# A change to a kernel

A Trainium2 kernel in raw Bass. Each change is traced through the code before it is run; then its result is given, and at the end why.

## The inputs

From the reference program:

~~~python
kernel_name = 'mk_conv_seq_d4_conv_nhwc512_r4_7338f1'
~~~

The reference program's inputs, by name, type and shape:

~~~text
x: float32 [8, 32, 32, 128]
L0_conv_gn_scale: float32 [128]
L0_conv_gn_bias: float32 [128]
L0_conv_w_qkv: float32 [128, 384]
L0_conv_w_out: float32 [128, 128]
L0_conv_b_out: float32 [128]
L1_conv_t: float32 [8]
L1_conv_gn_scale: float32 [128]
L1_conv_gn_bias: float32 [128]
L1_conv_w_qkv: float32 [128, 384]
L1_conv_b_qkv: float32 [384]
L1_conv_w_out: float32 [128, 128]
L1_conv_b_out: float32 [128]
L2_conv_ln_g: float32 [128]
L2_conv_ln_b: float32 [128]
L2_conv_Wq: float32 [128, 128]
L2_conv_bq: float32 [128]
L2_conv_Wk: float32 [128, 128]
L2_conv_bk: float32 [128]
L2_conv_Wv: float32 [128, 128]
L2_conv_bv: float32 [128]
L2_conv_Wp: float32 [128, 128]
L2_conv_bp: float32 [128]
L3_conv_gamma: float32 [128]
L3_conv_beta: float32 [128]
L3_conv_wq: float32 [128, 128]
L3_conv_bq: float32 [128]
L3_conv_wk: float32 [128, 128]
L3_conv_bk: float32 [128]
L3_conv_wv: float32 [128, 128]
L3_conv_bv: float32 [128]
L3_conv_wp: float32 [128, 128]
L3_conv_bp: float32 [128]
~~~

## The kernel

This version passes the check below. Parts that the changes do not touch are left out, as marked.

~~~python
from contextlib import ExitStack
import numpy as np
import concourse.bass as bass
from concourse import mybir
P = 128
IMAGES, TOKENS, CHANNELS = 8, 1024, 128
HEADS, HD = 8, 16
GROUP = 4
KT = TOKENS // P
HALF = TOKENS // 2
QT = KT // 2
LAYERS_WITH_HEADS = 2
HEAD_STAGES = [(0, 0), (0, 1)] + [s for i in range(IMAGES - 2) for s in ((1, i), (0, i + 2))] + [(1, 6), (1, 7)]
FULL_STAGES = [(2, 0), (2, 1)] + [s for i in range(IMAGES - 2) for s in ((3, i), (2, i + 2))] + [(3, 6), (3, 7)]
FULLS_AFTER = {4: 1, 6: 2, 8: 2, 10: 2, 12: 2, 14: 2, 15: 5}
ROUNDS_OF_STAGE = 4
STAGE_SLOTS = KT * ROUNDS_OF_STAGE
ROUNDS = ROUNDS_OF_STAGE * len(HEAD_STAGES)
SLOTS = KT * ROUNDS
TILES = GROUP * KT
PROB_RING = 3
WORK_BANKS = 3
SUMS = 8
HEAD_SCALE = float(HD) ** -0.5
FULL_SCALE = float(CHANNELS) ** -0.5
GN_EPS, LN_EPS = 1e-5, 1e-3
Q_PART = [0, 0, 1]
K_PART = [0, 1, 0]
PARTS = 2
PARTS_RING = 3
STACK = HD * len(Q_PART)
SHIFT = 2
SHIFTS = 2 * SHIFT
ROWS = P // 2
HEAD_PAIRS = HEADS // 2
F32, F32R = mybir.dt.float32, mybir.dt.float32r
ALU = mybir.AluOpType
ACT = mybir.ActivationFunctionType
AX_X = mybir.AxisListType.X
GN_STEPS, LN_STEPS = 8, 8
NO_BANK = ("stats", "apply", "lnstats0", "lnstats1", "lnapply0", "lnapply1")
SMALL = ("gn1", "gn2")
TAKEN_BY_ACT = ("in", "up", "back", "v")
PROJECTIONS = ("k0", "k1", "q0", "q1", "v0", "v1")
SPLIT = ("k0", "k1", "q0", "q1")
NORM = ("stats", "gn1", "gn2", "apply")
def half_of(name):
    return int(name[-1]) if name[-1] in "01" else 0
def kind_of(name):
    return name if name in ("gn1", "gn2") else name.rstrip("01")
class Plan:
    FIRST_TILES = 40
    def __init__(self):
        self.beats, self.head_beat, self.full_beat = [], {}, {}
        n = 0
        for g in range(len(HEAD_STAGES)):
            for s in range(STAGE_SLOTS):
                self.head_beat[g, s] = len(self.beats)
                self.beats.append(("head", STAGE_SLOTS * g + s))
            for _ in range(KT * FULLS_AFTER.get(g, 0)):
                self.full_beat[n] = len(self.beats)
                self.beats.append(("full", n))
                n += 1
        self.full_tiles = n
        self.full_index = {s: k for k, s in enumerate(FULL_STAGES)}
        self.head_index = {s: g for g, s in enumerate(HEAD_STAGES)}
        self.extra, self.available = {}, {}
        self.place_chunks()
        self.tiles = self.place_tiles()
        self.shifted = set()
        self.order = self.first()
        for b in range(len(self.beats)):
            self.order += self.beat(b)
        m = self.full_tiles // 2 - 1
        self.order += self.full_values(2 * m + 1) + [("y", m)]
        self.place_remainders()
        self.count()
    def in_pairs(self, item):
        return item[0] in ("pair", "scores", "turn") or item[0] == "chunk" and item[1] not in NO_BANK + SMALL
    def place_remainders(self):
        for n in reversed(range(len(self.order))):
            if self.order[n][0] != "chunk" or self.order[n][1] not in SPLIT:
                continue
            at, uses = n + 1, 0
            while at < len(self.order) and self.order[at][0] not in ("tile", "write"):
                uses += self.in_pairs(self.order[at])
                if uses == 2:
                    break
                at += 1
            else:
                at += at < len(self.order) and self.order[at][0] == "tile"
            self.order.insert(at, ("rest", *self.order[n][1:]))
    def put(self, beat, *items):
        self.extra.setdefault(beat, []).extend(items)
    def h(self, g, slot):
        return self.head_beat[g, 0] + slot
    def f(self, k, t):
        return self.full_beat[KT * k] + t
    def chain(self, beat, layer, image, names):
        for n in names:
            for m in n.split("+"):
                self.put(beat, ("chunk", m, layer, image))
            beat += 1
        return beat
    def project(self, beat, layer, image, names):
        end = self.chain(beat, layer, image, names)
        if layer < LAYERS_WITH_HEADS:
            g = self.head_index[layer, image]
            at = {}
            for n in names:
                for m in n.split("+"):
                    at[m] = beat
                beat += 1
            for c, n in enumerate(SPLIT):
                self.put(at[n] + 1, ("write", g, c))
                if c % 2:
                    self.put(at[n] + 2, ("read", g, n[0]))
            self.available[g] = at["q1"]
        return end
    def place_chunks(self):
        h, f, put = self.h, self.f, self.put
        one = list(PROJECTIONS)
        two = ["k0+k1+q0+q1", "v0+v1"]
        ln = ["up", "lnstats0", "lnstats1", "lnapply0", "lnapply1", "back"]
        ln_fast = ["up", "lnstats0+lnstats1", "lnapply0+lnapply1", "back"]
        last = IMAGES - 1
        for i in range(IMAGES):
            g0, g1 = self.head_index[0, i], self.head_index[1, i]
            k2, k3 = self.full_index[2, i], self.full_index[3, i]
            if i == 1:
                self.project(h(0, 1), 0, i, one)
            if i >= 2:
                at = h(g0 - 2, {2: 16, 3: 23, 4: 18}.get(i, 14))
                put(at - 3, ("load", i))
                at = self.chain(at, 0, i, ["in", "stats", "gn1", "gn2"])
                self.chain(at + (1 if i == 4 else 0), 0, i, ["apply"])
                self.project(h(g0 - 1, 1), 0, i, one)
            self.chain(h(g0, 28), 0, i, ["out0"])
            self.chain(h(g0 + 1, 4), 0, i, ["out1"])
            late = i in (0, last)
            self.chain(h(g0 + 1, 5 if i == 0 else 7), 1, i, NORM)
            if late:
                self.project(h(g1 - 1, 9 if i == 0 else 11), 1, i, one)
            elif g1 - 2 in FULLS_AFTER:
                self.project(h(g1 - 1, 0) - KT * FULLS_AFTER[g1 - 2] + 3, 1, i, ["k0", "k1", "q0", "q1", "v0+v1"])
            else:
                self.project(h(g1 - 1, 1), 1, i, one)
            self.chain(h(g1, 28), 1, i, ["out0"])
            if i == 0:
                self.chain(h(g1 + 1, 4), 1, i, ["out1"])
            else:
                put(h(g1, 31) + 1, ("chunk", "out1", 1, i))
            if i < 2:
                end = self.chain(h(2 * i + 3, 6 if i == 0 else 1), 2, i, ln)
                self.project(end + 1, 2, i, one)
            elif i < last:
                self.chain(f(k2 - 1, 1), 2, i, ln_fast)
                self.project(h(2 * i + 3, 1), 2, i, one)
            else:
                self.project(self.chain(f(k2 - 1, 1), 2, i, ln_fast), 2, i, two)
            up = ["up", *NORM]
            if i < last - 2:
                at = h(2 * i + 6, 1 if 2 * i + 6 == 14 else 13)
                self.project(self.chain(at, 3, i, up), 3, i, one)
            elif i == last - 2:
                self.project(self.chain(h(15, 13), 3, i, up), 3, i, one)
            else:
                self.project(self.chain(f(k3 - 1, 1), 3, i, ["up", "stats", "gn1+gn2", "apply"]), 3, i, two)
    def place_tiles(self):
        ready = [0] * len(HEAD_STAGES)
        for g, b in self.available.items():
            slots = self.STACK_SLOTS
            while slots > 0:
                slots -= 1 if self.beats[b][0] == "head" else 2
                b += 1
            ready[g] = b
        tiles = [(r, n) for r in range(ROUNDS) for n in range(TILES)]
        ends = len(self.beats)
        time, most, least = [0.0], [self.FIRST_TILES], [self.FIRST_TILES]
        for b, (kind, _) in enumerate(self.beats):
            time.append(time[-1] + (1.0 if kind == "head" else self.FULL_BEAT_WEIGHT))
            most.append(TILES * ROUNDS_OF_STAGE * sum(r <= b for r in ready))
            least.append(0)
        for r in range(1, ROUNDS):
            due, slots = self.head_beat[r // ROUNDS_OF_STAGE, KT * (r % ROUNDS_OF_STAGE)], self.DUE_BEFORE
            while slots > 0 and due > 0:
                due -= 1
                slots -= 1.0 if self.beats[due][0] == "head" else self.FULL_BEAT_WEIGHT
            for b in range(max(due, ready[r // ROUNDS_OF_STAGE] + 5), ends + 1):
                least[b] = max(least[b], TILES * (r + 1))
        least = [min(low, high) for low, high in zip(least, most)]
        done, at = [float(self.FIRST_TILES)], 0
        while at < ends:
            low, high, low_at, high_at, to = -1.0, 1e9, at, at, at
            while to < ends and low <= high:
                to += 1
                span = time[to] - time[at]
                if (least[to] - done[at]) / span >= low:
                    if (least[to] - done[at]) / span > high:
                        to, slope = high_at, high
                        break
                    low, low_at = (least[to] - done[at]) / span, to
                if (most[to] - done[at]) / span <= high:
                    if (most[to] - done[at]) / span < low:
                        to, slope = low_at, low
                        break
                    high, high_at = (most[to] - done[at]) / span, to
            else:
                to, slope = low_at, low
            done += [done[at] + slope * (time[b] - time[at]) for b in range(at + 1, to + 1)]
            at = to
        counts = [int(d + 1e-6) for d in done]
        at = {b: tiles[counts[b]:counts[b + 1]] for b in range(ends)}
        at[-1] = tiles[:self.FIRST_TILES]
        return at
    STACK_SLOTS = 11
    FULL_BEAT_WEIGHT = 1.6
    DUE_BEFORE = 5
    def first(self):
        order = [("load", 0), ("constants",), ("load", 1), ("merge",)]
        for i in range(2):
            order += [("chunk", n, 0, i) for n in ("in", *NORM)]
            if i == 0:
                for n in PROJECTIONS:
                    order.append(("chunk", n, 0, i))
                    if n in SPLIT:
                        order.append(("write", i, SPLIT.index(n)))
                    if n in ("k1", "q1"):
                        order.append(("read", i, n[0]))
                order.append(("biases",))
        return order + sum(self.tiles_of(-1), [])
    def tiles_of(self, b):
        groups = []
        for r, n in self.tiles.get(b, []):
            groups.append([("tile", r, n)])
            if n == 3 and r > 0 and ("shift", r - 1) not in self.shifted:
                groups[-1].append(("shift", r - 1))
                self.shifted.add(groups[-1][-1])
        for r, n in self.tiles.get(b - 1, [])[-1:]:
            if n == TILES - 1 and ("shift", r) not in self.shifted:
                groups[:1] = [(groups[0] if groups else []) + [("shift", r)]]
                self.shifted.add(("shift", r))
        return groups
    PATTERNS = {0: "PCPV", 1: "TPCPV", 2: "TPCTPV", 3: "TPCTPTV", 4: "TPCTTPTV"}
    def beat(self, b):
        kind, n = self.beats[b]
        groups, extra = self.tiles_of(b), list(self.extra.get(b, []))
        kinds = [self.beats[a][0] if 0 <= a < len(self.beats) else None for a in range(b - 2, b + 3)]
        def take(count):
            taken = sum(groups[:count], [])
            del groups[:count]
            return taken
        if kind == "head":
            r, s = n // KT, n % KT
            first, second = kinds[1] == "full", kinds[0] == "full" and kinds[1] == "head"
            own = not first and not second
            pairs = [("pair", 2 * n), ("pair", 2 * n + 1)] if own else []
            values = []
            if first:
                values.append(("y", self.beats[b - 1][1] // 2))
            elif n > 0:
                values.append(("values", n - 1))
                if s == 0:
                    values.append(("outputs", r - 1))
            if s == 3 and r % 4 in (3, 0) and r > 0 and not self.follows_full(n - 3):
                values.append(("back", r - 1))
            order = []
            for step in self.PATTERNS[min(4, len(groups))]:
                if step == "P" and pairs:
                    order.append(pairs.pop(0))
                elif step == "T" and groups:
                    order += groups.pop(0)
                elif step == "V":
                    order += values
                elif step == "C":
                    order += extra
            order += sum(groups, [])
            if kinds[3] == "full":
                m = self.beats[b + 1][1]
                order += [("scores", m), ("values", n), ("outputs", r), ("scores", m + 1)]
                groups = self.tiles_of(b + 1)
                order += take(len(groups) - 2) + [("back", r)] + take(2)
            return order
        if kinds[1] == "head":
            groups = []
        m = n // 2
        order = [("turn", n)]
        if n % 2 and kinds[0] == "full":
            order.append(("y", m - 1))
        order += take(2)
        if kinds[4] == "full":
            order.append(("scores", n + 2))
        elif "head" in kinds[3:]:
            u = self.beats[b + (1 if kinds[3] == "head" else 2)][1]
            order.append(("pair", 2 * u + (1 if kinds[3] == "head" else 0)))
        if kinds[1] == "full":
            order += self.full_values(n - 1)
        order += take(len(groups)) + extra
        if kinds[3] == "head":
            u = self.beats[b + 2][1]
            order += self.full_values(n)[:QT // 2] + [("pair", 2 * u)]
            order += self.full_values(n)[QT // 2:] + [("pair", 2 * u + 1)]
        return order
    def full_values(self, n):
        return [("pv", n // 2, QT * (n % 2) + k) for k in range(QT)]
    def follows_full(self, u):
        b = self.head_beat[u // STAGE_SLOTS, u % STAGE_SLOTS]
        return b > 0 and self.beats[b - 1][0] == "full"
    def count(self):
        self.bank, self.before, held, n = {}, {}, {}, 0
        self.use, self.takes, self.chunks = {}, {}, []
        self.gn, self.ln, self.roots, self.tile_nth = {}, {}, {}, {}
        self.pairs_before, pairs_held = {}, {}
        self.probs_before, probs_held = {}, {}
        self.outs_before, outs_held = {}, None
        self.tmp_before, tmp_held = {}, None
        ring = 0
        self.half, self.rows_first, self.upper = {}, {}, {}
        for item in self.order:
            kind = item[0]
            if kind == "tile":
                self.tile_nth[item] = len(self.tile_nth)
                rows = item[2] % 2
            if kind == "pair":
                self.rows_first[item] = 1 - rows
            if kind in ("tile", "shift") or kind == "chunk" and item[1] in SMALL:
                bank = n % WORK_BANKS
                n += 1
                self.bank[item], self.before[item] = bank, held.get(bank)
                held[bank] = item
            elif self.in_pairs(item):
                self.half[item] = ring % 2
                ring += 1
                self.pairs_before[item] = pairs_held.get(self.half[item])
                pairs_held[self.half[item]] = item
            if kind == "shift" or kind == "chunk" and item[1] not in NO_BANK:
                self.use[item] = len(self.use)
            if kind == "chunk" and item[1] in SPLIT:
                self.upper[item[1:]] = len(self.upper)
            elif kind in ("shift", "rest") or kind == "chunk" and item[1] not in NO_BANK:
                taken = ("chunk", *item[1:]) if kind == "rest" else item
                self.takes[taken] = sum(self.taker(c) == self.taker(item) for c in self.takes)
            if kind == "chunk" and item[1] == "stats":
                self.gn[item[2:]] = len(self.gn)
            if kind == "chunk" and item[1] == "lnstats0":
                self.ln[item[2:]] = len(self.ln)
            if kind == "chunk" and item[1] in ("gn2", "lnstats1"):
                self.roots[item[2:]] = len(self.roots)
        phase = []
        first = {}
        for b, (kind, n) in enumerate(self.beats):
            if kind == "head":
                phase.append(n)
                if b + 1 == len(self.beats) or self.beats[b + 1][0] == "full":
                    for u in phase:
                        first[u] = phase[0]
                    phase = []
        self.prob = {u: (u - first[u] + 2) % PROB_RING for u in first}
        for b, (kind, n) in enumerate(self.beats):
            if kind == "head":
                at = self.prob[n]
                self.probs_before["exp", n] = probs_held.get(at)
                probs_held[at] = ("values", n)
            else:
                if n % 2 == 0:
                    at = 2 - n // 2 % 2
                    self.probs_before["turn", n // 2] = probs_held.get(at)
                    probs_held[at] = ("pv", n // 2)
                if self.beats[b - 1][0] == "head":
                    start, before = n, probs_held.get(0)
                self.probs_before["f_exp", n] = before if n - start < 2 else ("turned", n - 2)
                probs_held[0] = ("turned", n)
        for item in self.order:
            if item[0] == "values" and item[1] % KT == 0:
                self.outs_before["values", item[1] // KT], outs_held = outs_held, ("outputs", item[1] // KT)
            if item[0] == "pv" and item[2] == 0:
                self.outs_before["pv", item[1]], outs_held = outs_held, ("y", item[1])
        for item in self.order:
# ... lines 379 to 387 left out
    def taker(self, item):
        return "act" if item[0] == "chunk" and kind_of(item[1]) in TAKEN_BY_ACT else "dve"
def attention_blocks(nc, x, weights, vectors, averages, out):
    plan = Plan()
    with ExitStack() as ctx:
        def sb(name, shape, dt=F32):
            return ctx.enter_context(nc.sbuf_tensor(name, shape, dt))
        def psum(name, shape, dt=F32):
            return ctx.enter_context(nc.psum_tensor(name, shape, dt))
        def sem(name):
            return ctx.enter_context(nc.semaphore(name))
# ... lines 399 to 412 left out
        k_full = sb("k_full", [P, 2, PARTS, TOKENS], F32R)
# ... lines 414 to 448 left out
        def w_of(layer, n):
            return w[:, (3 * layer + n) * P:(3 * layer + n + 1) * P]
        def w_out(layer, g=0):
            n = 12 + (2 * layer + g if layer < 2 else 2 + layer)
            return w[:, n * P:(n + 1) * P]
        def vec_of(layer, n):
            return vec[:, 5 * layer + n:5 * layer + n + 1]
        pairs = psum("pairs", [P, 2, 2, HALF])
        outs = psum("outs", [P, HALF])
        work = psum("work", [P, WORK_BANKS, HALF])
        scratch = {n: nc.dram_tensor(f"{n}_scratch", [len(Q_PART), HD, 2, HEADS, HALF], F32, kind="Internal").ap()
# ... lines 460 to 481 left out
        upper_ready = sem("upper_ready")
# ... lines 483 to 505 left out
        y_stored = [sem("y0_stored"), sem("y1_stored")]
        def taken(*chunk):
            item = chunk if chunk[0] == "shift" else ("chunk", *chunk)
            return taken_by[plan.taker(item)], plan.takes[item] + 1
        def bank_of(item):
            if item in plan.bank:
                return work[:, plan.bank[item], :]
            both = pairs[:, plan.half[item], :, :]
            return both[:, 0, :] if item[0] == "chunk" and item[1][-1] in "01" else both.rearrange("p a k -> p (a k)")
        def tiles_of(half):
            return slice(QT * half, QT * (half + 1))
        def columns_of(half):
            return slice(HALF * half, HALF * (half + 1))
        def heads_of(r):
            return GROUP // 2 * (r // 2 % 2), r % 2, r // ROUNDS_OF_STAGE % 2
        def h_of(layer, i):
            return h1[:, i % 2, :] if layer == 1 else h[:, :]
        def normed_of(layer, i):
            return tmp_columns if layer == 3 else x0[:, i % 2, :]
        def loaded_image(i):
            return y2[:, 1, :, :] if i == 1 else tmp[:, :, :]
        def image_at(tensor, i):
            return tensor[i].rearrange("(p j) c -> p j c", j=KT)
        def full_stage(n):
            return (n // KT, *FULL_STAGES[n // KT])
        def parts_of(name, layer, i):
            if layer < LAYERS_WITH_HEADS:
                both = parts[:, (4 * plan.head_index[layer, i] + SPLIT.index(name)) % PARTS_RING, :, :]
            else:
                to = q_full if name[0] == "q" else k_full
                both = to[:, plan.full_index[layer, i] % 2, :, columns_of(half_of(name))]
            return both[:, 0, :], both[:, 1, :]
        def bias_of(name, layer):
            return qbias[:, layer:layer + 1] if name[0] == "q" else vec_of(layer, 3)
        def y_done(layer, i, pairs_of_tiles):
            return f_y, QT * plan.full_index[layer, i] + pairs_of_tiles
        def tmp_free(use):
            before = plan.tmp_before[use]
            if before is None:
                return None
            if before[0] == "load":
                return taken("in", 0, before[1])
            if before[0] == "ln":
                return taken("back", 2, before[1])
            return h_ready, plan.gn[3, before[1]] + 1
        with nc.Block() as block:
            @block.sync
            def _(sp):
                def load(i):
                    if i >= 2:
                        sp.wait_ge(*tmp_free(("load", i)))
                    sp.dma_start(loaded_image(i), image_at(x, i)).then_inc(image_loaded[i % 2], 16)
                def write(g, c):
                    n, half, at = SPLIT[c][0], half_of(SPLIT[c]), (4 * g + c) % PARTS_RING
                    sp.wait_ge(*taken(SPLIT[c], *HEAD_STAGES[g]))
                    if g > 0:
                        sp.wait_ge(stacked[n], 32 * g)
                    for b, part in enumerate(K_PART if n == "k" else Q_PART):
                        to = scratch[n][b, :, half, :, :].rearrange("r h t -> h r t")
                        sp.dma_start(to, parts[:, at, part, :].bitcast(F32)).then_inc(parts_out[at], 16)
                def read(g, n):
                    to, first = (ks, 0) if n == "k" else (qs, 2)
                    if g == 0:
                        sp.wait_ge(ones_ready if n == "k" else zeros_ready, 2)
                    if g >= 2:
                        sp.wait_ge(pair_full, 2 * STAGE_SLOTS * (g - 1))
                    for c in range(4 * g + first, 4 * g + first + 2):
                        sp.wait_ge(parts_out[c % PARTS_RING], 48 * (c // PARTS_RING + 1))
                    for half in range(2):
                        rows = to[ROWS * half:ROWS * half + STACK, g % 2, :, :, :].rearrange("r a m t -> r (a m) t")
                        heads = scratch[n].rearrange("b r a (m h) t -> h (b r) (a m) t", h=2)
                        sp.dma_start(rows.bitcast(F32), heads[half]).then_inc(stacked[n], 16)
                def shift(r):
                    first, a, i = heads_of(r)
                    sp.wait_ge(*taken("shift", r))
                    for half in range(2):
                        for j in range(SHIFT):
                            at = ROWS * (half + 1) - SHIFT + j
                            row = qs[at:at + 1, i, a, first:first + GROUP // 2, :]
                            part = shift_parts[TILES // 4 * half:TILES // 4 * (half + 1), j, :]
                            sp.dma_start(row.rearrange("o h (n q) -> o (h n) q", n=QT).bitcast(F32),
                                         part.bitcast(F32)).then_inc(shift_in[r % 2], 16)
                def store(m):
                    k, layer, i = full_stage(2 * m)
                    final = k + 1 == len(FULL_STAGES)
                    if layer != 3 or m % 2 == 0 and not final:
                        return
                    tiles = slice(2 * (m % QT) - (0 if final else 2), 2 * (m % QT) + 2)
                    sp.wait_ge(f_y, m + 1)
                    sp.dma_start(image_at(out, i)[:, tiles, :], y2[:, i % 2, tiles, :]
                                 ).then_inc(y_stored[i % 2], 16)
# ... lines 597 to 623 left out
            def _(pool):
                def inverse_root(layer, i):
                    n = KT if layer == 2 else 1
                    if layer == 2:
                        pool.wait_ge(ln_step, LN_STEPS * plan.ln[layer, i] + 6)
                    else:
                        pool.wait_ge(*taken("gn2", layer, i))
                    nc.gpsimd.tensor_tensor(rstd[:, 0:n], var_eps[:, 0:n], minus_half[:, 0:n],
                                            ALU.pow).then_inc(rstd_ready, 1)
                def scale_outputs(r):
                    g, half = r // 2 % 2, r % 2
                    pool.wait_ge(o_inverse, r + 1)
                    if r >= ROUNDS_OF_STAGE:
                        pool.wait_ge(o_ready, 2 * (r // ROUNDS_OF_STAGE - 1) + half + 1)
                    inv = o_inv[:, :].unsqueeze(2).to_broadcast([P, HALF // 32, HD])
                    nc.gpsimd.tensor_tensor(o_both[:, half, :, HD * g:HD * (g + 1)], o_turn[:, :, 0:HD], inv,
                                            ALU.mult).then_inc(o_scaled, 1)
                def add_bias(layer, i):
                    if layer == 2:
                        pool.wait_ge(ln_step, LN_STEPS * (plan.ln[layer, i] + 1))
                        to = x2tok[:, :, :]
                    else:
                        pool.wait_ge(*taken("up", 3, i))
                        to = y2[:, i % 2, :, :]
                    if plan.full_index[layer, i] == 0:
                        pool.wait_ge(biases_ready, 1)
                    bias = obias_row[:, layer - 2, :].unsqueeze(1).to_broadcast([P, KT, CHANNELS])
                    nc.gpsimd.tensor_tensor(to, to, bias, ALU.add).then_inc(skip_ready, 1)
# ... lines 652 to 667 left out
            def _(act):
                def chunk(item):
# ... lines 670 to 707 left out
                    last.then_inc(taken_by["act"], 1)
                def shift(r):
                    act.wait_ge(bank_full, plan.use["shift", r] + 1)
                    if r > 0:
                        act.wait_ge(shift_in[(r - 1) % 2], 16 * SHIFTS * ((r + 1) // 2))
                    nc.scalar.copy(shift_parts[:, 0, :], bank_of(("shift", r))[0:TILES // 2, 0:P]
                                   ).then_inc(shift_hi, 1)
                def probs_free(use):
                    before = plan.probs_before[use]
                    if before is None:
                        return
                    kind, n = before
                    if kind == "values":
                        act.wait_ge(pv_done, n + 1)
                    elif kind == "turned":
                        act.wait_ge(f_turned, n + 1)
                    elif kind == "pv":
                        act.wait_ge(f_pv, n + 1)
                def exp(t):
                    u, n = t // 2, t % 2
                    if n == 0:
                        probs_free(("exp", u))
                    act.wait_ge(pair_full, t + 1)
                    nc.scalar.activation(probs[:, plan.prob[u], 2 * n:2 * n + 2, :],
                                         pairs[:, plan.half["pair", t], :, :], ACT.Exp,
                                         scale=HEAD_SCALE).then_inc(exp_done, 1)
                def full_exp(n):
                    act.wait_ge(f_max, n + 1)
                    probs_free(("f_exp", n))
                    nc.scalar.activation(p_full[:, n % 2, :], bank_of(("scores", n)), ACT.Exp,
                                         bias=neg_max1[:, n % SUMS:n % SUMS + 1],
                                         accum_out=sum1[:, n % SUMS:n % SUMS + 1]).then_inc(f_exp, 1)
                def full_copy(n):
                    act.wait_ge(f_turned, n + 1)
                    m = n // 2
                    if n % 2 == 0:
                        probs_free(("turn", m))
                    nc.scalar.copy(pT_full[m % 2][:, :, P * (n % 2):P * (n % 2 + 1)],
                                   bank_of(("turn", n)).rearrange("p (k q) -> p k q", q=P)).then_inc(f_copied, 1)
                act.wait_ge(qbias_ready, 4)
                for item in plan.order:
# ... lines 749 to 760 left out
            def _(dve):
                def chunk(item):
# ... lines 763 to 768 left out
                    if kind == "stats":
                        dve.wait_ge(*taken({0: "in", 1: "out1", 3: "up"}[layer], 0 if layer == 1 else layer, i))
                        for t in range(2):
                            nc.vector.bn_stats(stats[:, t, :], normed_of(layer, i)[:, columns_of(t)]
# ... lines 773 to 775 left out
                    elif kind == "gn1":
                        dve.wait_ge(bank_full, plan.use[item] + 1)
                        nc.vector.tensor_copy(gmean[:, :], bank_of(item)[:, 0:1]).then_inc(taken_by["dve"], 1)
                        dve.wait_ge(*taken(name, layer, i))
                        nc.vector.tensor_tensor(dev[:, :], mv[:, 0, 0:1], gmean[:, :], ALU.subtract
                                                ).then_inc(gn_step, 1)
# ... lines 782 to 800 left out
                    elif kind == "lnstats":
                        if half == 0:
                            dve.wait_ge(*taken("up", layer, i))
                        for j in range(QT * half, QT * (half + 1)):
                            last = nc.vector.bn_stats(stats[:, j, :], x2tok[:, j, :])
# ... lines 806 to 822 left out
                    elif kind == "out":
# ... lines 824 to 827 left out
                        nc.vector.scalar_tensor_tensor(x_of[:, i % 2, columns_of(half)], bank_of(item),
                                                       obias[:, layer:layer + 1], x_of[:, i % 2, columns_of(half)],
                                                       ALU.add, ALU.add).then_inc(taken_by["dve"], 1)
                def rest(name, layer, i):
                    upper, to = parts_of(name, layer, i)
                    dve.wait_ge(upper_ready, plan.upper[name, layer, i] + 1)
                    nc.vector.scalar_tensor_tensor(to, bank_of(("chunk", name, layer, i)), bias_of(name, layer),
                                                   upper.bitcast(F32), ALU.add, ALU.subtract
                                                   ).then_inc(taken_by["dve"], 1)
                def shift(r):
                    dve.wait_ge(shift_hi, r + 1)
                    nc.vector.tensor_tensor(shift_parts[:, 1, :], bank_of(("shift", r))[0:TILES // 2, 0:P],
                                            shift_parts[:, 0, :].bitcast(F32), ALU.subtract
                                            ).then_inc(taken_by["dve"], 1)
                def tile_maximum(r, n):
                    t = plan.tile_nth["tile", r, n]
                    dve.wait_ge(tile_full, t + 1)
                    column = TILES // 2 * (n % 2) + n // 2
                    nc.vector.tensor_reduce(part_max[:, r % 2, column:column + 1], bank_of(("tile", r, n)),
                                            AX_X, ALU.max, negate=True).then_inc(tile_max, 1)
                    if n == TILES - 1:
                        dve.wait_ge(tile_max, t + 1)
                        nc.vector.tensor_reduce(neg_max[:, r % 2, :],
                                                part_max[:, r % 2, :].rearrange("p (n a) -> p n a", a=2),
                                                AX_X, ALU.min).then_inc(max_ready, 1)
                def turn_outputs(r):
                    dve.wait_ge(pv_done, KT * (r + 1))
                    if r > 0:
                        dve.wait_ge(o_scaled, r)
                    nc.vector.transpose(o_turn[:, :, :].rearrange("p b c -> p (b c)"), outs[:, :]
                                        ).then_inc(o_turned, 1)
                    dve.wait_ge(o_turned, r + 1)
                    nc.vector.reciprocal(o_inv[:, :], o_turn[:, :, HD]).then_inc(o_inverse, 1)
                def turn_back(r):
                    dve.wait_ge(o_scaled, r + 1)
                    if r > ROUNDS_OF_STAGE:
                        last_out = ("out1", *HEAD_STAGES[r // ROUNDS_OF_STAGE - 1])
                        if r % 2:
                            last_out = ("out0", *HEAD_STAGES[r // ROUNDS_OF_STAGE])
                        dve.wait_ge(bank_full, plan.use["chunk", *last_out] + 1)
                    elif r % 2:
                        dve.wait_ge(bank_full, plan.use["chunk", "out0", *HEAD_STAGES[0]] + 1)
                    nc.vector.transpose(oT[:, :],
                                        o_both[:, r % 2, :, :].rearrange("p b c -> p (b c)")).then_inc(o_ready, 1)
                def full_max(n):
                    dve.wait_ge(f_scores, n + 1)
                    nc.vector.tensor_reduce(neg_max1[:, n % SUMS:n % SUMS + 1],
                                            bank_of(("scores", n)), AX_X, ALU.max, negate=True).then_inc(f_max, 1)
                def full_inverse(n):
                    dve.wait_ge(f_exp, n + 1)
                    nc.vector.reciprocal(inv1[:, n % SUMS:n % SUMS + 1], sum1[:, n % SUMS:n % SUMS + 1]
                                         ).then_inc(f_inv, 1)
# ... lines 880 to 895 left out
                def zeros(half):
                    first = ROWS * half + ROWS // 2
                    nc.vector.memset(q_stack[first:first + ROWS // 2, :].bitcast(F32), 0.0).then_inc(zeros_ready, 1)
# ... lines 899 to 905 left out
                for item in plan.order:
# ... lines 907 to 909 left out
                    elif kind == "biases":
# ... lines 911 to 914 left out
                        for layer in (2, 3):
                            nc.vector.tensor_scalar(w_of(layer, 0), w_of(layer, 0), FULL_SCALE, None, ALU.mult
                                                    ).then_inc(scaled_ready, 1)
                        for n, column in enumerate((22, 23, 14, 19)):
                            nc.vector.tensor_copy(bias_columns[:, n, :],
                                                  vec[:, column:column + 1].to_broadcast([P, P])
# ... lines 921 to 930 left out
                        nc.vector.tensor_copy(w_of(3, 2), outs[:, 2 * P:3 * P]).then_inc(products_kept, 1)
                    elif kind == "tile":
                        tile_maximum(*item[1:])
                    elif kind == "rest":
                        rest(*item[1:])
                    elif kind == "shift":
                        shift(item[1])
                    elif kind == "outputs":
                        turn_outputs(item[1])
                    elif kind == "back":
                        turn_back(item[1])
                    elif kind == "scores":
                        full_max(item[1])
                    elif kind == "turn":
                        full_inverse(item[1])
                    elif kind == "y":
                        full_output(item[1])
            @block.tensor
            def _(pe):
                def wait_for_bank(item):
                    before = plan.before[item]
                    if before is None:
                        return
                    if before[0] == "tile":
                        pe.wait_ge(tile_max, plan.tile_nth[before] + 1)
                    elif before[0] == "shift":
                        pe.wait_ge(*taken(*before))
                    else:
                        pe.wait_ge(*taken(*before[1:]))
                def turn(bank, blocks, source):
                    for n, j in enumerate(blocks):
                        last = nc.tensor.transpose(bank[:, P * n:P * (n + 1)], source(j), ident)
                    return last
                def chunk(item):
                    _, name, layer, i = item
                    if name in NO_BANK:
                        return
                    kind, half = kind_of(name), half_of(name)
                    bank = bank_of(item)
                    if name in SMALL:
                        wait_for_bank(item)
                    else:
                        wait_for_pairs(item)
                    if kind == "in":
                        pe.wait_ge(image_loaded[i % 2], 16 * (i // 2 + 1))
                        last = turn(bank, range(KT), lambda j: loaded_image(i)[:, j, :])
                    elif kind == "up" and layer == 2:
                        pe.wait_ge(*taken("out1", 1, i))
                        last = turn(bank, range(KT), lambda j: h1[:, i % 2, P * j:P * (j + 1)])
                    elif kind == "up":
                        pe.wait_ge(*y_done(2, i, QT))
                        last = turn(bank, range(KT), lambda j: y2[:, i % 2, j, :])
                    elif kind == "back":
                        pe.wait_ge(ln_step, LN_STEPS * (plan.ln[layer, i] + 1))
                        last = turn(bank, range(KT), lambda j: tmp[:, j, :])
                    elif kind == "gn1":
                        pe.wait_ge(gn_step, GN_STEPS * plan.gn[layer, i] + 3)
                        last = nc.tensor.matmul(bank[:, 0:1], group_avg[layer], mv[:, 0, 0:1],
                                                start=True, stop=True)
                    elif kind == "gn2":
                        pe.wait_ge(gn_step, GN_STEPS * plan.gn[layer, i] + 5)
                        last = nc.tensor.matmul(bank[:, 0:1], group_avg[layer], var_in[:, :],
                                                start=True, stop=True)
                    elif kind in ("q", "k", "v"):
                        if layer == 2:
                            pe.wait_ge(*taken("back", 2, i))
                        else:
                            pe.wait_ge(h_ready, plan.gn[layer, i] + 1)
                        if (layer, i) == (0, 0):
                            pe.wait_ge(weights_loaded, 16)
                        if kind == "v":
                            if (layer, i) == (2, 0):
                                pe.wait_ge(products_kept, 2)
                            for j in range(QT):
                                t = QT * half + j
                                last = nc.tensor.matmul(bank[:, P * j:P * (j + 1)],
                                                        h_of(layer, i)[:, P * t:P * (t + 1)], w_of(layer, 2),
                                                        start=True, stop=True)
                        else:
                            if (name, layer, i) == ("q0", 2, 0):
                                pe.wait_ge(scaled_ready, 2)
                            last = nc.tensor.matmul(bank, w_of(layer, "qk".index(kind)),
                                                    h_of(layer, i)[:, columns_of(half)], start=True, stop=True)
                    elif kind == "out":
                        pe.wait_ge(weights_merged, 16 * GROUP)
                        pe.wait_ge(o_ready, 2 * plan.head_index[layer, i] + half + 1)
                        last = nc.tensor.matmul(bank, w_out(layer), oT[:, :], start=True, stop=True)
                    last.then_inc(bank_full, 1)
                def shift(r):
                    wait_for_bank(("shift", r))
                    pe.wait_ge(max_ready, r + 1)
                    nc.tensor.transpose(bank_of(("shift", r))[0:TILES // 2, 0:P], neg_max[:, r % 2, :], ident
                                        ).then_inc(bank_full, 1)
                def score_tile(r, n):
                    first, a, i = heads_of(r)
                    heads, t, keys, half = first + n // (2 * KT), n // 4 % QT, n // 2 % 2, n % 2
                    rows = slice(ROWS * half, ROWS * (half + 1) - SHIFT)
                    if n == 0 and r % ROUNDS_OF_STAGE == 0:
                        for name in "kq":
                            pe.wait_ge(stacked[name], 32 * (r // ROUNDS_OF_STAGE + 1))
                    wait_for_bank(("tile", r, n))
                    nc.tensor.matmul(bank_of(("tile", r, n)), qs[rows, i, a, heads, P * t:P * (t + 1)],
                                     ks[rows, i, keys, heads, :], start=True, stop=True).then_inc(tile_full, 1)
                def wait_for_pairs(item):
                    before = plan.pairs_before[item]
                    if before is None:
                        return
                    if before[0] == "pair":
                        pe.wait_ge(exp_done, before[1] + 1)
                    elif before[0] == "scores":
                        pe.wait_ge(f_exp, before[1] + 1)
                    elif before[0] == "turn":
                        pe.wait_ge(f_copied, before[1] + 1)
                    else:
                        pe.wait_ge(*taken(*before[1:]))
                def pair(t):
                    u, n = t // 2, t % 2
                    r, key = u // KT, u % KT
                    first, a, i = heads_of(r)
                    if key == 0 and n == 0:
                        pe.wait_ge(shift_in[r % 2], 16 * SHIFTS * (r // 2 + 1))
                    wait_for_pairs(("pair", t))
                    start = plan.rows_first["pair", t]
                    for half in (start, 1 - start):
                        rows = slice(ROWS * half, ROWS * (half + 1))
                        last = nc.tensor.matmul(pairs[:, plan.half["pair", t], half, :],
                                                ks[rows, i, key // QT, first + n, P * (key % QT):P * (key % QT + 1)],
                                                qs[rows, i, a, first + n, :], start=True, stop=True)
                    last.then_inc(pair_full, 1)
                def wait_for_outs(before):
                    if before is None:
                        return
                    if before[0] == "outputs":
                        pe.wait_ge(o_turned, before[1] + 1)
                    else:
                        pe.wait_ge(f_y, before[1] + 1)
                def values(u):
                    r, key = u // KT, u % KT
                    first, a, i = heads_of(r)
                    pe.wait_ge(exp_done, 2 * (u + 1))
                    if key == 0:
                        before = plan.outs_before["values", r]
                        if r == 0:
                            pe.wait_ge(products_kept, 2)
                        wait_for_outs(before)
                    for n in range(GROUP):
                        at = (HD + 1) * (2 * first + n)
                        last = nc.tensor.matmul(outs[2 * HD * n:2 * HD * (n + 1), :],
                                                v_heads[:, i, key, at:at + 2 * HD],
                                                probs[:, plan.prob[u], n, :],
                                                start=key == 0, stop=key == KT - 1)
                    last.then_inc(pv_done, 1)
                def full_scores(n):
                    k, layer, i = full_stage(n)
                    if n % KT == 0:
                        pe.wait_ge(*taken("q1", layer, i))
                    wait_for_pairs(("scores", n))
                    queries = slice(P * (n % KT), P * (n % KT + 1))
                    products = list(zip(Q_PART, K_PART))
                    for q, key in products:
                        for half in range(2):
                            last = nc.tensor.matmul(pairs[:, plan.half["scores", n], half, :],
                                                    q_full[:, k % 2, q, queries], k_full[:, k % 2, key, columns_of(half)],
                                                    start=(q, key) == products[0], stop=(q, key) == products[-1])
                    last.then_inc(f_scores, 1)
                def full_turn(n):
                    pe.wait_ge(f_exp, n + 1)
                    wait_for_pairs(("turn", n))
                    turn(bank_of(("turn", n)), range(KT), lambda j: p_full[:, n % 2, P * j:P * (j + 1)]
                         ).then_inc(f_turned, 1)
                def full_values(m, step):
                    at, layer, i = full_stage(2 * m)
                    j = step // QT
                    if step == 0:
                        pe.wait_ge(*taken("v1", layer, i))
                        wait_for_outs(plan.outs_before["pv", m])
                    if step % QT == 0:
                        pe.wait_ge(f_copied, 2 * m + j + 1)
                    for k in range(2 * (step % QT), 2 * (step % QT) + 2):
                        last = nc.tensor.matmul(outs[:, P * j:P * (j + 1)], pT_full[m % 2][:, k, P * j:P * (j + 1)],
                                                v_full[:, at % 2, k, :], start=k == 0, stop=k == KT - 1)
                    if step == KT - 1:
                        last.then_inc(f_pv, 1)
                def biases():
# ... lines 1115 to 1132 left out
                for item in plan.order:
# ... lines 1134 to 1136 left out
                    elif kind == "biases":
                        biases()
                    elif kind == "tile":
                        score_tile(*item[1:])
                    elif kind == "shift":
                        shift(item[1])
                    elif kind == "pair":
                        pair(item[1])
                    elif kind == "values":
                        values(item[1])
                    elif kind == "scores":
                        full_scores(item[1])
                    elif kind == "turn":
                        full_turn(item[1])
                    elif kind == "pv":
                        full_values(*item[1:])
def kernel(**inputs):
# ... lines 1154 to 1158 left out
    C = CHANNELS
    def by_kind(w):
        return w.reshape(w.shape[0], HEADS, 3, HD).transpose(0, 2, 1, 3).reshape(w.shape[0], 3 * C)
    def padded(w):
        n = w.shape[1]
        rows = np.zeros((HEADS, 2 * HD, n), w.dtype)
        rows[:, :HD] = w.reshape(HEADS, HD, n)
        return rows.reshape(2, P, n).transpose(1, 0, 2).reshape(P, 2 * n)
# ... lines 1167 to 1174 left out
    vectors = np.stack([
# ... lines 1176 to 1180 left out
        axis=1)
    block8 = np.kron(np.eye(C // 8), np.full((8, 8), 1 / 8)).astype(np.float32)
    block4 = np.kron(np.eye(C // 4), np.full((4, 4), 1 / 4)).astype(np.float32)
    averages = np.concatenate([block8, block4,
                               np.eye(C, dtype=np.float32)], axis=1)
# ... lines 1186 to 1189 left out
    args = [nc.dram_tensor(n, v.shape, _mybir.dt.from_np(v.dtype), kind="ExternalInput").ap()
            for n, v in arrays.items()]
    out = nc.dram_tensor("out", (IMAGES, TOKENS, C), _mybir.dt.float32, kind="ExternalOutput").ap()
# ... lines 1193 to 1196 left out
~~~

## The check

Each version is built for the chip and then run in the instruction-level simulator with its race detector on. The run must end, and the outputs must be finite and agree with the reference within bounds. A version can fail by a data race, a semaphore race, a deadlock, NaN or inf, wrong values, a read of memory that it has not written, or a refusal by the build. The simulator fills memory that was never written with NaN and refuses most reads of bytes that still belong to an earlier tile.

## Change 1, to the kernel above

~~~diff
--- before.py
+++ after.py
@@ -43,6 +43,7 @@
 TAKEN_BY_ACT = ("in", "up", "back", "v")
 PROJECTIONS = ("k0", "k1", "q0", "q1", "v0", "v1")
 SPLIT = ("k0", "k1", "q0", "q1")
+HALVES = PROJECTIONS + ("out0", "out1")
 NORM = ("stats", "gn1", "gn2", "apply")
 def half_of(name):
     return int(name[-1]) if name[-1] in "01" else 0
@@ -68,6 +69,8 @@
         self.place_chunks()
         self.tiles = self.place_tiles()
         self.shifted = set()
+        self.narrow = {c for b, (kind, _) in enumerate(self.beats) if kind == "full"
+                       for c in self.extra.get(b, []) if c[0] == "chunk" and c[1] in HALVES}
         self.order = self.first()
         for b in range(len(self.beats)):
             self.order += self.beat(b)
@@ -76,20 +79,26 @@
         self.place_remainders()
         self.count()
     def in_pairs(self, item):
-        return item[0] in ("pair", "scores", "turn") or item[0] == "chunk" and item[1] not in NO_BANK + SMALL
+        return (item[0] in ("pair", "scores", "turn") or
+                item[0] == "chunk" and item[1] not in NO_BANK + SMALL and item not in self.narrow)
+    def in_work(self, item):
+        return (item[0] in ("tile", "shift") or item[0] == "chunk" and item[1] not in NO_BANK and
+                not self.in_pairs(item))
     def place_remainders(self):
         for n in reversed(range(len(self.order))):
-            if self.order[n][0] != "chunk" or self.order[n][1] not in SPLIT:
+            item = self.order[n]
+            if item[0] != "chunk" or item[1] not in SPLIT:
                 continue
-            at, uses = n + 1, 0
-            while at < len(self.order) and self.order[at][0] not in ("tile", "write"):
-                uses += self.in_pairs(self.order[at])
-                if uses == 2:
+            at, pairs, works = n + 1, 0, 0
+            while at < len(self.order) and self.order[at][0] not in ("tile", "write", "values"):
+                pairs += self.in_pairs(self.order[at])
+                works += self.in_work(self.order[at])
+                if pairs == 2 or works == WORK_BANKS:
                     break
                 at += 1
             else:
                 at += at < len(self.order) and self.order[at][0] == "tile"
-            self.order.insert(at, ("rest", *self.order[n][1:]))
+            self.order.insert(at, ("rest", *item[1:]))
     def put(self, beat, *items):
         self.extra.setdefault(beat, []).extend(items)
     def h(self, g, slot):
@@ -154,13 +163,13 @@
                 end = self.chain(h(2 * i + 3, 6 if i == 0 else 1), 2, i, ln)
                 self.project(end + 1, 2, i, one)
             elif i < last:
-                self.chain(f(k2 - 1, 1), 2, i, ln_fast)
-                self.project(h(2 * i + 3, 1), 2, i, one)
+                end = self.chain(f(k2 - 1, 1), 2, i, ln_fast)
+                self.project(end, 2, i, ["k0+k1", "q0+q1", "v0+v1"])
             else:
                 self.project(self.chain(f(k2 - 1, 1), 2, i, ln_fast), 2, i, two)
             up = ["up", *NORM]
             if i < last - 2:
-                at = h(2 * i + 6, 1 if 2 * i + 6 == 14 else 13)
+                at = h(6, 13) if i == 0 else h(2 * i + 5, 1)
                 self.project(self.chain(at, 3, i, up), 3, i, one)
             elif i == last - 2:
                 self.project(self.chain(h(15, 13), 3, i, up), 3, i, one)
@@ -242,6 +251,7 @@
                 self.shifted.add(("shift", r))
         return groups
     PATTERNS = {0: "PCPV", 1: "TPCPV", 2: "TPCTPV", 3: "TPCTPTV", 4: "TPCTTPTV"}
+    CHUNK_PATTERNS = {0: "PCPV", 1: "TPCPV", 2: "TPCTPV", 3: "TPCTPTV", 4: "TPCTTPTV"}
     def beat(self, b):
         kind, n = self.beats[b]
         groups, extra = self.tiles_of(b), list(self.extra.get(b, []))
@@ -265,7 +275,8 @@
             if s == 3 and r % 4 in (3, 0) and r > 0 and not self.follows_full(n - 3):
                 values.append(("back", r - 1))
             order = []
-            for step in self.PATTERNS[min(4, len(groups))]:
+            chunk = any(c[0] == "chunk" and c[1] not in NO_BANK for c in extra)
+            for step in (self.CHUNK_PATTERNS if chunk else self.PATTERNS)[min(4, len(groups))]:
                 if step == "P" and pairs:
                     order.append(pairs.pop(0))
                 elif step == "T" and groups:
@@ -323,7 +334,7 @@
                 rows = item[2] % 2
             if kind == "pair":
                 self.rows_first[item] = 1 - rows
-            if kind in ("tile", "shift") or kind == "chunk" and item[1] in SMALL:
+            if self.in_work(item):
                 bank = n % WORK_BANKS
                 n += 1
                 self.bank[item], self.before[item] = bank, held.get(bank)
@@ -967,7 +978,7 @@
                         return
                     kind, half = kind_of(name), half_of(name)
                     bank = bank_of(item)
-                    if name in SMALL:
+                    if item in plan.bank:
                         wait_for_bank(item)
                     else:
                         wait_for_pairs(item)
@@ -1083,6 +1094,7 @@
                 def full_scores(n):
                     k, layer, i = full_stage(n)
                     if n % KT == 0:
+                        pe.wait_ge(*taken("k1", layer, i))
                         pe.wait_ge(*taken("q1", layer, i))
                     wait_for_pairs(("scores", n))
                     queries = slice(P * (n % KT), P * (n % KT + 1))
~~~

### Trace

1. The hunks, in diff order.
 - `HALVES` is a new name tuple: the projections plus out0 and out1.
 - `self.narrow` collects the chunks of full beats whose names are in `HALVES`. It is built after `place_chunks` and before `first()`.
 - `in_pairs` excludes narrow chunks, and the new `in_work` sends them to the three `work` banks.
 - `place_remainders` also stops at "values" and at three work uses.
 - The layer 2 projections of images 2..6 move from head beats to `f(k2-1, 5..7)`.
 - The layer 3 chains of images 1..4 move to `h(2*i+5, 1)`.
 - `CHUNK_PATTERNS` has the same contents as `PATTERNS`.
 - `count` assigns `bank` by `in_work`.
 - PE chooses its bank wait by `item in plan.bank`.
 - `full_scores` gains a wait for `taken("k1")`.

2. Shapes and membership. Chunk items in `extra` are `("chunk", m, layer, image)`, the same tuples as in `order`, so the set matches. `bank_of` returns `work[:, bank, :]`, [P, 512] fp32, one 2 KiB bank. The old view `both[:, 0, :]` was also [P, 512]. `in_pairs` and `in_work` are disjoint, and PE picks its wait by the same dictionary as `bank_of`. The v matmuls write four disjoint 128-column parts with `start=True, stop=True`, so nothing accumulates across them. Operands stay legal.

3. Where the narrow chunks fall. FULLS_AFTER gives stage 0 after head 4, stages 1,2 after 6, 3,4 after 8, 5,6 after 10, 7,8 after 12, 9,10 after 14 and 11..15 after 15. Layer 2 image 2 has k2=3, so its beats are f(2,5..7). Image 4 has f(6,5..7) and image 6 f(10,5..7). Layer 1 images 2..6 project at f(0,3), f(1,3), f(3,3), f(5,3), f(7,3) onward. Layer 1 out1 of images 1..7 falls on the first full beat of a phase.

4. Can `scores(8k)` wait for a q1 that PE issues later? It is placed in beat f(k-1,6), before that beat's extras, but only where stages k-1 and k are contiguous. For images 2..6, k2-1 is 2,4,6,8,10, each the last stage of its phase, and stage k2 opens a later phase. Image 7 has k2=13, and its `two` list puts k0,k1,q0,q1 at f(12,5), before `scores(104)` in f(12,6). No cycle arises.

5. Can a `rest` sit after the very tile that needs its bank? This happens if two work uses precede a tile, since the loop stops at the tile with works=2 and steps past it. Four chunks in one beat would be the case: k0 bank a, k1 b, q0 c, q1 a, then a tile in b.
 The `two` lists run only at f(12,5) and later, after every head stage, so no tile remains. There `rest k0` goes before q1 (works=3). For k1 the scan counts q0, q1, then turn (pairs 1) and scores (pairs 2), and breaks before scores. For q1 it is likewise before scores, which is needed because PE's scores wait for `taken("q1")`.

6. The middle case, f(2,5) with k0+k1. After k0: k1 (works 1), turn(22) (pairs 1), then a tile if any. That tile takes the third bank, so placing the rest behind it is safe. A second tile takes k0's bank, and `rest k0` then `rest k1` stand before it on DVE. With no tile, the pair in f(2,6) is the second pairs use and breaks the scan. q0 and q1 follow the same count into f(2,7). For layer 1 the split chunks are one per beat: k0, turn, tile, rest. k1 is followed at once by `write` of k0 and the rest goes before it.

7. Does ACT reach v0 and v1 before PE needs those banks? In f(2,7) the order is turn, tiles, pair, pv, remaining tiles, v0, v1, pv, pair. ACT's `exp` for the first preissued pair waits on `f_pv` of m-1, whose matmuls follow the pair in f(2,6). Between them PE executes no work-bank item, so no new wait enters. The tiles before the pair wait at most for the rests of k0 and k1, whose ACT part would stand earlier. The body of ACT's `chunk` is left out.

8. The pairs ring loses members in full beats. The sequence is scores m, scores m+1, turn m, scores m+2, turn m+1. Turn m reuses the half of scores m and waits `f_exp`. Scores m+2 waits for exp m+1. Turn m+1 waits `f_copied` of m. Every predecessor is earlier in plan order.

9. q_full and k_full slots: k=3 writes slot 1 during stage 2, and stage 1 used slot 1. PE issues k0's matmul after all stage 1 scores, and MATMULs complete in program order according to the Trainium skill's TensorE page. A consumer that waits for `bank_full` is therefore behind the old readers. Layer 3 image 1 has k=4, slot 0, at h(7,6), after stage 2 is done. Images 2, 3, 4 have k=6,8,10 at heads 9, 11, 13, after stages 4, 6, 8.

10. The single `h` buffer. Layer 2 image 2 is read at f(2,5..7). Layer 3 image 1 applies at h(7,5) and projects at 6..11. Layer 0 image 5 applies at h(7,18) and projects at h(8,1..6). Head 9 repeats this with images 2 and 6, head 11 with 3 and 7. Head 13 has no layer 0 chain. Lifetimes do not overlap. Each apply follows a gn2 matmul, which PE issues after the previous v1. The apply lines themselves are left out.

11. Is the layer 3 input ready? `y_done(2,1,QT)` asks `f_y >= 8`, and stage 1's outputs finish before h(7,1). Image 2 asks 16, stage 3, which lies after head 8. The order of add_bias remains (3,0), (2,2), (3,1), (2,3), so a `skip_ready` threshold by stage keeps its meaning.

12. `tmp`. Layer 3 image 1 uses it in h(7,1..5), and `load 5` is at h(7,11). The predecessor kinds are then "ln", the layer 3 apply, and "load", all three handled by `tmp_free`. The lines that build `tmp_before` are left out. The gn scratch is not shared at one time, since layer 1 chains are in even heads at slots 7..10, layer 0 chains in odd heads at slots from 14 and the moved layer 3 chains in odd heads at slots 1..5.

13. The extra k1 wait in `full_scores` is on the same DVE counter as q1 and lower, hence harmless. "values" as a stop only moves a rest earlier. `CHUNK_PATTERNS` changes no order.

14. Weighing. The riskiest new access is a tile or chunk reusing a work bank held by a split projection. It is closed by `pe.wait_ge(*taken(*before[1:]))` together with `works == WORK_BANKS` and the absence of tiles wherever four chunks share a beat. No printed line leads to a failure. The remaining risk lies in unseen waits of `chunk` and `count` that might depend on the old placement. The forecast is a pass.

Verdict before the run: it passes the check (chance of passing: 83 in 100).

### Result

The version passed the check.

## Why change 1 passed

A near version failed with a data race:

~~~text
RaceCondition: Single-core race (core 0)
READ(k_full) without proper synchronization with prior op WRITE(k_full) which is DVE instruction #3245, but this READ is only synchronized with DVE instructions through #3243.
[cut]
~~~

From that version to this one:

~~~diff
--- before.py
+++ after.py
@@ -1095,4 +1095,5 @@
                     k, layer, i = full_stage(n)
                     if n % KT == 0:
+                        pe.wait_ge(*taken("k1", layer, i))
                         pe.wait_ge(*taken("q1", layer, i))
                     wait_for_pairs(("scores", n))
~~~

The riskiest place is the first `scores` item of a full stage whose q and k parts are projected together by `"k0+k1+q0+q1"`, such as layer 2, image 7 at f(12,5). These four chunks are now in `narrow`, so they count as work uses.

`place_remainders` runs in reverse. The rest of q1 goes before scores(104). The scan from q0 counts one work use and breaks at the same scores, so its rest lands after that of q1. k1 counts two and lands after both. k0 reaches `works == WORK_BANKS` at q1 and stops there. The DVE order is rest k0, q1, q0, k1.

All rests increment one counter, so `taken("q1")` is two lower than `taken("k1")`. The wait on q1 alone leaves two rest writes unordered: that of k1, the remainder part of the upper column half of `k_full`, and that of q0 in `q_full`. The added `pe.wait_ge(*taken("k1", layer, i))` covers the last rest, and so all four.

The near version lacks only that line. Its message has the read synchronized through #3243 and the write at #3245, which fits q1, q0, k1; the message names no chunk, so this pair is likely. Before the change every projection chunk was a pairs use, the rests kept chunk order, and the q1 wait sufficed. The deciding rule, that a wait covers only increments up to its value, comes from the code and the message.

On a chip. No chip run of this version is shown, and a pass in the simulator leaves that open.

The trace in hindsight. No step reached the deciding fact, the order of the rests. Step 13 is false: the k1 wait is "on the same DVE counter as q1 and lower, hence harmless". In the four-chunk beats it is higher by two and necessary. Step 5 found that the rests of k1 and q1 both go before scores, but skipped q0 and did not ask which comes first after reverse insertion. Step 12 is false for image 0: "layer 1 chains are in even heads at slots 7..10", while its chain starts at `h(1, 5)`. Step 14 named bank reuse as riskiest and missed the k_full read. Steps 7, 10 and 12 leaned on left-out lines; the pass settles those doubts for the simulator only.

To carry over. When a change alters where deferred writes are inserted, recompute their order on the shared counter, including insertions made in reverse at one point, and check that each reader waits for the highest count among the writes it needs.
